# A change to a kernel

A Trainium2 kernel in raw Bass. Each change is traced through the code before it is run; then its result is given, and at the end why.

## The inputs

From the reference program:

~~~python
kernel_name = 'mk_metaformer_d2_conv_nchw256_c907f2'
~~~

The reference program's inputs, by name, type and shape:

~~~text
x: float32 [1, 256, 64, 64]
L0_conv_w_qkv: float32 [768, 256]
L0_conv_w_proj: float32 [256, 256]
L0_conv_temperature: float32 [8, 1, 1]
L0_ffn_router_w: float32 [8, 256]
L0_ffn_w1: float32 [8, 256, 256]
L0_ffn_b1: float32 [8, 256]
L0_ffn_w2: float32 [8, 256, 256]
L0_ffn_b2: float32 [8, 256]
L1_conv_theta_w: float32 [128, 256]
L1_conv_theta_b: float32 [128]
L1_conv_phi_w: float32 [128, 256]
L1_conv_phi_b: float32 [128]
L1_conv_g_w: float32 [128, 256]
L1_conv_g_b: float32 [128]
L1_conv_wz_w: float32 [256, 128]
L1_conv_wz_b: float32 [256]
L1_ffn_Wg: float32 [256, 8]
L1_ffn_bg: float32 [8]
L1_ffn_W1: float32 [8, 256, 1024]
L1_ffn_b1: float32 [8, 1024]
L1_ffn_W2: float32 [8, 1024, 256]
L1_ffn_b2: float32 [8, 256]
~~~

## The kernel

This version passes the check below. Parts that the changes do not touch are left out, as marked.

~~~python
from contextlib import ExitStack
import concourse.bass as bass
from concourse import mybir
F32 = mybir.dt.float32
F16 = mybir.dt.float16
BF16 = mybir.dt.bfloat16
I32 = mybir.dt.int32
ACT = mybir.ActivationFunctionType
ALU = mybir.AluOpType
AX = mybir.AxisListType
ds = bass.ds
P = 128
D = 256
KB = D // P
HW = 64
S = HW * HW
NT = S // P
# ... lines 18 to 24 left out
W_SCALE = 64.0
QK_SCALE = 64.0
# ... lines 27 to 29 left out
VN = 2 * DH + 1
V_LO = slice(0, DH)
V_HI = slice(DH, 2 * DH)
GROUP = 2
# ... lines 34 to 62 left out
def make_qkv(nc, x_dram, w_dram, temp_dram, ident32, ident16, xc, wn, tau, qk, vs):
# ... lines 64 to 70 left out
    with ctx:
        sb = lambda name, shape, dt=F32: ctx.enter_context(nc.sbuf_tensor("qkv_" + name, shape, dt))
        ps = lambda name, shape: ctx.enter_context(nc.psum_tensor("qkv_" + name, shape, F32))
# ... lines 74 to 134 left out
        def _(act):
# ... lines 136 to 140 left out
            def root(g):
                act.wait_ge(gathered, g + 1)
                c = slice(g * GT, (g + 1) * GT)
                act.activation(sd[:, c], mv[:, c, 1], ACT.Sqrt, bias=eps[:, 0:1]).then_inc(rooted, 1)
# ... lines 145 to 183 left out
        def _(dve):
# ... lines 185 to 200 left out
            def scales(g):
                c = slice(g * GT, (g + 1) * GT)
                dve.wait_ge(rooted, g + 1)
                dve.reciprocal(rstd[:, c], sd[:, c]).then_inc(scaled, 1)
                dve.wait_ge(scaled, 2 * g + 1)
                dve.tensor_scalar(rstd_w[:, c], rstd[:, c], 1.0 / W_SCALE, None, ALU.mult).then_inc(scaled, 1)
            def values_low(g):
                for i in range(GT):
                    t = g * GT + i
                    dve.wait_ge(v_high, t + 1)
                    dve.scalar_tensor_tensor(out=vs[:, t, :, V_LO], in0=by_head(pv[t % NV][:, 0:D]),
                                             scalar=rstd_w[:, t:t + 1], in1=vs[:, t, :, V_HI], op0=ALU.mult,
                                             op1=ALU.subtract).then_inc(v_low, 1)
# ... lines 214 to 234 left out
            dve.tensor_reduce(wmean[:, :], wn[:, :, :], AX.X, ALU.add).then_inc(w_step, 1)
# ... lines 236 to 238 left out
            for m in range(MO):
                dve.tensor_scalar(wn[:, m, :], wn[:, m, :], wmean[:, m:m + 1], None, ALU.add).then_inc(w_cent, 1)
            for n, (k, m0, m1) in enumerate(W_PARTS):
                dve.wait_ge(w_high, n + 1)
                c = slice(m0 * P, m1 * P)
                dve.scalar_tensor_tensor(out=wl[:, k, c], in0=pt[n % 2][:, 0:(m1 - m0) * P], scalar=W_SCALE,
                                         in1=wh[:, k, c], op0=ALU.mult, op1=ALU.subtract).then_inc(w_low, 1)
# ... lines 246 to 258 left out
        def _(pool):
# ... lines 260 to 264 left out
            def heads_low(g):
                for i in range(GT):
                    to = halves(g * GT + i)
# ... lines 268 to 280 left out
        def _(pe):
            def turn(g):
                pe.wait_ge(xl_ready, g + 1)
                for n in range(g * GT // 2, (g + 1) * GT // 2):
                    if n >= 2:
                        pe.wait_ge(counted, 2 * (n - 1))
                    for t in (2 * n, 2 * n + 1):
                        for k in range(KB):
                            to = pt[n % 2][:, t % 2 * D + k * P:t % 2 * D + (k + 1) * P]
# ... lines 290 to 322 left out
def attention(nc, qk, vs, tau, ident16, aout, sorted_rows):
    ctx = ExitStack()
    with ctx:
        sb = lambda name, shape, dt: ctx.enter_context(nc.sbuf_tensor(name, shape, dt))
        ps = lambda name, shape, dt=F32: ctx.enter_context(nc.psum_tensor(name, shape, dt))
# ... lines 328 to 383 left out
        def _(pool):
            def add_halves(c):
                pool.wait_ge(rec_ready, c + 1)
                pool.tensor_tensor(osum[:, :, :], osb[:, :, 0:DH], osb[:, :, DH:2 * DH], ALU.add).then_inc(sum_step, 1)
            def divide(c):
                pool.wait_ge(sum_step, c + 1)
                image = aout[:, :, :].rearrange("p k (r h d) -> p (k r) h d", h=HEADS, d=DH)
                pool.tensor_tensor(image[:, ds((c % NCH) * SPT, SPT), ds(c // NCH, 1), :].squeeze(2), osum[:, :, :],
                                   rec[:, :].unsqueeze(2).broadcast_to([P, SPT, DH]), ALU.mult).then_inc(osb_used, 1)
# ... lines 393 to 399 left out
            for i, g in enumerate(FULL):
                both = vs[:, g * GROUP + GROUP - 1, :, :]
# ... lines 402 to 414 left out
        def _(act):
# ... lines 416 to 430 left out
            def step(c, u, more, before=True):
                for g in range(NGRP):
# ... lines 433 to 435 left out
                    act.activation(prob[g % PBUF][:, :], scores[g % 2][:, :], ACT.Exp,
                                   scale=1.0 / (QK_SCALE * QK_SCALE)).then_inc(prob_ready, 1)
# ... lines 438 to 449 left out
        def _(sp):
# ... lines 451 to 453 left out
            def place(turn, u):
# ... lines 455 to 463 left out
            def zero_rows(c):
                for rows in sorted_rows:
                    sp.dma_start(rows[ds(c * P * ZROWS, P * ZROWS), :].rearrange("(a p) c -> p a c", p=P),
                                 zero[:, :, :].broadcast_to([P, ZROWS, RW])).then_inc(zeroed, 16)
# ... lines 468 to 478 left out
            def step(c, u, more):
                if more:
                    place(c + NCH, u)
# ... lines 482 to 488 left out
        def _(dve):
# ... lines 490 to 497 left out
            dve.tensor_scalar(shift[:, :], shift[:, :], -1.0, P_SHIFT * LN2, ALU.mult, ALU.add).then_inc(shift_ready, 1)
            dve.wait_ge(shift_ready, 3)
            dve.tensor_scalar(shift_rows[3 * DH:4 * DH, :, :], shift[3 * DH:4 * DH, :].unsqueeze(2)
                              .broadcast_to([DH, HEADS, CHUNK]), QK_SCALE, None, ALU.mult).then_inc(shift_set, 1)
# ... lines 502 to 504 left out
            def low(c, g):
# ... lines 506 to 508 left out
                dve.tensor_tensor(l[:, 0:n], p[:, 0:n], high(p)[:, 0:n], ALU.subtract).then_inc(low_ready, 1)
            def invert(c):
                dve.wait_ge(out_taken, c + 3)
                dve.reciprocal(rec[:, :], osb[:, :, 2 * DH]).then_inc(rec_ready, 1)
# ... lines 513 to 533 left out
        def _(pe):
# ... lines 535 to 546 left out
            def times_v(c, g, u):
                pe.wait_ge(low_ready, c * NGRP + g + 1)
                for i in range(GROUP):
                    if g in FULL and i == GROUP - 1:
                        v = vfull[:, FULL.index(g), ds(c // NCH, 1), :].squeeze(1)
                        for j in range(SPT):
                            cols = slice(i * CHUNK + j * P, i * CHUNK + (j + 1) * P)
                            last = pe.matmul(outp[:, u, j * VN + DH:(j + 1) * VN], prob[g % PBUF][:, cols], v,
                                             start=False, stop=False, skip_group_check=True)
                        continue
                    v = vs[:, g * GROUP + i, ds(c // NCH, 1), 0:VN].squeeze(1)
                    for j in range(SPT):
                        cols = slice(i * CHUNK + j * P, i * CHUNK + (j + 1) * P)
                        to = outp[:, u, j * VN:(j + 1) * VN]
                        pe.matmul(to, high(prob[g % PBUF])[:, cols], v, start=(g == 0 and i == 0 and j == 0),
                                  stop=False, skip_group_check=True)
                        last = pe.matmul(to, plow[g % PBUF][:, cols], v, start=False,
                                         stop=(g == NGRP - 1 and i == GROUP - 1), skip_group_check=True)
# ... lines 565 to 578 left out
            def step(c, u, more):
                for g in range(NGRP):
                    n = g + LOOK
                    if n == NGRP and more:
                        pe.wait_ge(placed[u], (c - u) // 2 * PLACE + PLACE + 16)
                    if n < NGRP or more:
# ... lines 585 to 589 left out
                    if g == 1 and more:
                        turn(c + NCH, u)
            pairs_of_chunks(pe, step)
E_N = 8
TOP = 2
ET = P
REGION = S
MAXT = (TOP * S + E_N * (ET - 1)) // ET
SROWS = E_N * REGION + P
NR = 4
RW = D + 1 + NR
SPARE = TOP * S
# ... lines 602 to 608 stand in the diff
    ctx = ExitStack()
    with ctx:
        sb = lambda n, shape, dt: ctx.enter_context(nc.sbuf_tensor(name + n, shape, dt))
        wn = [sb(f"wn{i}", [P, rows // P, cols], F32) for i, (_, rows, cols, _, _) in enumerate(weights)]
        wt = [sb(f"wt{i}", [P, cols // P, rows], F32) for i, (_, rows, cols, _, _) in enumerate(weights)]
        pt = [ctx.enter_context(nc.psum_tensor(name + f"pt{i}", [P, 512], F32)) for i in range(N)]
        w_in = [semaphore(nc, name + f"w_in{i}") for i in range(N)]
        turned = semaphore(nc, name + "turned")
        scaled = semaphore(nc, name + "scaled")
# ... lines 618 to 621 left out
        def _(sp):
            for i, (w_dram, _, _, _, _) in enumerate(weights):
                sp.dma_start(wn[i][:, :, :], w_dram.rearrange("(m p) c -> p m c", p=P)).then_inc(w_in[i], 16)
        @block.tensor
        def _(pe):
            for i, (_, rows, cols, _, _) in enumerate(weights):
# ... lines 628 to 634 left out
        def _(dve):
            for i, (_, rows, cols, _, _) in enumerate(weights):
                dve.wait_ge(turned, i + 1)
                dve.tensor_scalar(wt[i][:, :, :], pt[i][:, 0:rows * cols // P].rearrange("p (k r) -> p k r", r=rows),
                                  W_SCALE, None, ALU.mult).then_inc(scaled, 1)
            for i, (_, _, _, high, _) in enumerate(weights):
                dve.wait_ge(scaled, i + 1)
                dve.tensor_copy(high, wt[i][:, :, :]).then_inc(high_ready, 1)
            for i, (_, _, _, high, low) in enumerate(weights):
                dve.wait_ge(high_ready, i + 1)
                dve.tensor_tensor(low, wt[i][:, :, :], high, ALU.subtract).then_inc(low_ready, 1)
            dve.wait_ge(low_ready, N)
def project_attention(nc, x_dram, w_dram, aout, ident32, tok, stats):
    ctx = ExitStack()
    with ctx:
        sb = lambda name, shape, dt: ctx.enter_context(nc.sbuf_tensor(name, shape, dt))
        ps = lambda name, shape: ctx.enter_context(nc.psum_tensor(name, shape, F32))
# ... lines 652 to 690 left out
        def _(dve):
            for q in range(AQ):
                dve.wait_ge(ah_ready, q + 1)
                dve.tensor_tensor(al[:, :, q * AC:(q + 1) * AC], aout[:, :, q * AC:(q + 1) * AC],
                                  ah[:, :, q * AC:(q + 1) * AC], ALU.subtract).then_inc(al_ready, 1)
            dve.sem_inc(summed, 2)
            with dve.Fori(0, NG // 2) as it:
                for u in range(2 * GT):
# ... lines 699 to 702 left out
                    dve.scalar_tensor_tensor(out=t, in0=pp[u % 2][:, 0:D], scalar=1.0 / W_SCALE, in1=t,
                                             op0=ALU.mult, op1=ALU.add).then_inc(summed, 1)
# ... lines 705 to 728 left out
def make_routing_constants(nc, below, ones, steps, first, tile_no, tok2, base):
    made = semaphore(nc, "rc_set")
    with nc.sbuf_tensor("rc_regions", [P, E_N], F32) as regions, nc.Block() as block:
        @block.gpsimd
        def _(pool):
# ... lines 734 to 737 left out
            pool.affine_select(out=below[:, :], in_=ones[:, :], compare_op=ALU.is_gt, fill=0.0, base=0,
# ... lines 739 to 743 left out
            pool.iota(first[:, :], pattern=[[-1, E_N]], base=E_N, channel_multiplier=0,
# ... lines 745 to 747 left out
            pool.iota(tok2[:, :], pattern=[[TOP * P, NT]], base=0, channel_multiplier=TOP,
                      allow_small_or_imprecise_dtypes=True).then_inc(made, 1)
            pool.wait_ge(made, 8)
def dispatch(nc, name, tok, stats, F, by_probs, add_norm, gate_dram, gate_by_expert, gate_bias_dram, w1_dram, b1_dram,
             w2_dram, w1, w2, b1t, consts, weights, tile_expert, tile_row, tile_code, sorted_dram, ident16, ident32):
    below, ones, steps, first, tile_no, tok2, base = consts
# ... lines 754 to 756 left out
    with ctx:
        sb = lambda n, shape, dt=F32: ctx.enter_context(nc.sbuf_tensor(name + n, shape, dt))
        ps = lambda n, shape, dt=F32: ctx.enter_context(nc.psum_tensor(name + n, shape, dt))
        sem = lambda n: semaphore(nc, name + n)
        A = [P, G, E_N]
# ... lines 762 to 767 left out
        gates = sb("gates", [P, KB, 2 * E_N], F16)
        bias = sb("bias", [P, E_N])
        b1n = sb("b1n", [E_N * NF, P])
        xn = [sb(f"xn{u}", [P, D]) for u in range(NX)]
        xt = [sb(f"xt{u}", [P, 2 * KB, P], F16) for u in range(2)]
        rows = sb("rows", [P, RING, RW])
        halves = rows[:, :, :].bitcast(F16)
        tails = rows[:, :, D:RW]
        val = sb("val", A)
        tmp = sb("tmp", A)
        hot = sb("hot", [P, TOP, G, E_N])
        mask = sb("mask", A, F16)
        prod = sb("prod", [P, TOP, G, E_N])
        r = sb("r", [P, G])
        best = sb("best", [P, TOP, G])
        code = sb("code", [P, TOP, G])
        place = sb("place", [P, TOP, G])
        slots = [sb(f"slots{u}", [P, TOP, G], I32) for u in range(2)]
        seen = [sb(f"seen{u}", [P, E_N], F16) for u in range(2)]
        more = sb("more", [P, E_N])
# ... lines 788 to 797 left out
        pl = [ps(f"pl{u}", [P, G, 2 * E_N]) for u in range(2)]
        pr = ps("pr", [P, 512])
# ... lines 800 to 815 left out
        multiplied = sem("multiplied")
        step = sem("step")
        exped = sem("exped")
        ranked = sem("ranked")
        totalled = sem("totalled")
        slots_ready = sem("slots_ready")
        sent = [sem(f"sent{i}") for i in range(RING)]
# ... lines 823 to 827 left out
        for e in range(E_N):
            kn = WC // F if F < WC else 1
            for k in range(0, KB, kn):
                parts.append((w1_dram[e].rearrange("(k p) f -> p k f", p=P)[:, k:k + kn, :], w1[:, e, 0, k:k + kn, :],
                              w1[:, e, 1, k:k + kn, :], F))
            nn = WC // D
            for n in range(0, NF, nn):
                parts.append((w2_dram[e].rearrange("(n p) d -> p n d", p=P)[:, n:n + nn, :], w2[:, 0, e, n:n + nn, :],
                              w2[:, 1, e, n:n + nn, :], D))
# ... lines 837 to 845 stand in the diff
                src = gate_dram.rearrange("e (k p) -> p k e", p=P) if gate_by_expert else \
                    gate_dram.rearrange("(k p) e -> p k e", p=P)
                for k in range(KB):
                    sp.dma_start(gate[:, k, :], src[:, k, :]).then_inc(gate_in, 16)
            if gate_bias_dram is not None:
                sp.dma_start(bias[:, :], gate_bias_dram.partition_broadcast(P)).then_inc(gate_in, 16)
            sp.dma_start(b1n[:, :], b1_dram.rearrange("e (n p) -> (e n) p", p=P)).then_inc(b_in, 16)
            for i, (src, hi, lo, width) in enumerate(parts):
                if i >= 3:
                    sp.wait_ge(w_split, i - 2)
                sp.dma_start(wide(i), src).then_inc(w_in[i % 3], 16)
        marks = {}
        @block.vector
        def _(dve):
            n = 0
            def link(ins):
                nonlocal n
                n += 1
# ... lines 864 to 872 stand in the diff
                if t >= RING:
                    dve.wait_ge(sent[t % RING], 16 * TOP * (t // RING))
                dve.tensor_copy(row[:, 0:D], xn[t % NX][:, :]).then_inc(hi_ready, 1)
                if add_norm:
                    dve.tensor_tensor(tok[:, t, :], tok[:, t, :], xn[t % NX][:, :], ALU.add)
                dve.wait_ge(hi_ready, t + 1)
                dve.tensor_tensor(row[:, D:2 * D], xn[t % NX][:, :], row[:, 0:D], ALU.subtract).then_inc(kept, 1)
            def low(i):
                src, hi, lo, width = parts[i]
# ... lines 882 to 940 stand in the diff
                OV = [P, E_N, S // ET]
                link(dve.tensor_tensor(over[:, :, :], cnt[:, :].unsqueeze(2).broadcast_to(OV),
                                       steps[:, :].unsqueeze(1).broadcast_to(OV), ALU.is_gt))
                link(dve.tensor_reduce(tiles[:, :], over[:, :, :], AX.X, ALU.add))
                link(dve.tensor_copy(stops[0][:, :], tiles[:, :]))
                b, d = 0, 1
                while d < E_N:
                    dve.tensor_copy(stops[1 - b][:, 0:d], stops[b][:, 0:d])
                    link(dve.tensor_tensor(stops[1 - b][:, d:E_N], stops[b][:, d:E_N], stops[b][:, 0:E_N - d], ALU.add))
                    b, d = 1 - b, 2 * d
                OW = [P, MAXT, E_N]
                link(dve.tensor_tensor(past[:, :, :], tile_no[:, :].unsqueeze(2).broadcast_to(OW),
                                       stops[b][:, :].unsqueeze(1).broadcast_to(OW), ALU.is_ge))
                link(dve.tensor_reduce(owner[:, :], past[:, :, :], AX.X, ALU.add))
                link(dve.tensor_tensor(past[:, :, :], past[:, :, :], tiles[:, :].unsqueeze(1).broadcast_to(OW), ALU.mult))
                link(dve.tensor_reduce(begin[:, :], past[:, :, :], AX.X, ALU.add))
                dve.tensor_scalar(tile_expert[:, :], owner[:, :], float(E_N - 1), None, ALU.min)
                dve.tensor_scalar(tile_code[:, :], owner[:, :], -1.0, float(E_N), ALU.mult, ALU.add)
                link(dve.tensor_tensor(begin[:, :], tile_no[:, :], begin[:, :], ALU.subtract))
                link(dve.tensor_scalar(begin[:, :], begin[:, :], float(ET), None, ALU.mult))
                link(dve.scalar_tensor_tensor(out=begin[:, :], in0=owner[:, :], scalar=float(REGION), in1=begin[:, :],
                                              op0=ALU.mult, op1=ALU.add))
# ... lines 963 to 969 left out
            dve.reciprocal(rstd[:, :], sd[:, :]).then_inc(norm_step, 1)
# ... lines 971 to 974 left out
            dve.tensor_scalar(gate[:, :, :], gate[:, :, :], W_SCALE, None, ALU.mult).then_inc(gate_step, 1)
            if gate_bias_dram is not None:
                link(dve.tensor_scalar(bias[:, :], bias[:, :], W_SCALE, None, ALU.mult))
            dve.wait_ge(gate_step, 1)
            dve.tensor_copy(gates[:, :, 0:E_N], gate[:, :, :]).then_inc(gate_step, 1)
            dve.wait_ge(gate_step, 2)
            dve.tensor_tensor(gates[:, :, E_N:2 * E_N], gate[:, :, :], gates[:, :, 0:E_N], ALU.subtract
                              ).then_inc(gate_step, 1)
            for t in range(NT):
# ... lines 984 to 988 left out
                if t in route_after:
                    g = route_after[t]
                    route(g)
                    if g == NGR - 1:
                        tables()
                    for i in range(parts_before[g], parts_before[g + 1]):
                        low(i)
            dve.wait_ge(w_split, NP)
            dve.wait_ge(b_taken, 1)
        @block.scalar
        def _(act):
            def normed(t):
                if t >= NX:
                    act.wait_ge(kept, t - NX + 1)
                act.activation(xn[t % NX][:, :], tok[:, t, :], ACT.Identity, bias=shift[:, t:t + 1],
                               scale=rstd[:, t:t + 1]).then_inc(xn_ready, 1)
            def take(t):
                act.wait_ge(turned, t + 1)
                if t >= 2:
                    act.wait_ge(multiplied, t - 1)
                act.activation(xt[t % 2][:, :, :], px[t % 2][:, :, :], ACT.Copy).then_inc(xt_ready, 1)
            def high(i):
# ... lines 1011 to 1022 stand in the diff
            act.wait_ge(norm_step, 3)
            normed(0)
            normed(1)
            for t in range(NT):
                if t + 2 < NT:
                    normed(t + 2)
                take(t)
                if t + 1 in route_after and t + 1 < NT - 1:
                    g = route_after[t + 1]
                    weigh(g)
                    for i in range(parts_before[g], parts_before[g + 1]):
                        high(i)
            g = route_after[NT - 1]
            weigh(g)
            for i in range(parts_before[g], parts_before[g + 1]):
                high(i)
        @block.tensor
        def _(pe):
            def turn(t):
                pe.wait_ge(kept, t + 1)
                if t >= 2:
                    pe.wait_ge(xt_ready, t - 1)
                for q in range(2 * KB):
                    last = pe.transpose(px[t % 2][:, q, :], halves[:, t % RING, q * P:(q + 1) * P], ident16[:, :])
# ... lines 1047 to 1063 stand in the diff
                pe.matmul(to(0), ones[:, :], every(seen[g % 2][:, :], G), start=False, stop=False, skip_group_check=True)
                pe.matmul(to(0), ones[:, :], every(base[:, :], G), start=False, stop=True, skip_group_check=True
                          ).then_inc(ranked, 1)
            pe.wait_ge(b_in, 16)
            pe.transpose(pb[:, 0:E_N * NF], b1n[:, :], ident32[0:E_N * NF, 0:E_N * NF]).then_inc(b_turned, 1)
            pe.wait_ge(gate_step, 3)
            turn(0)
            for t in range(NT):
                if t + 1 < NT:
                    turn(t + 1)
                mult(t)
                if t + 1 in route_after and t + 1 < NT - 1:
                    rank(route_after[t + 1])
            rank(NGR - 1)
            pe.wait_ge(step, marks[NGR - 1, "seen"])
            pe.matmul(pt[:, 0:E_N], ones[:, :], seen[NGR % 2][:, :], start=True, stop=True).then_inc(totalled, 1)
# ... lines 1080 to 1088 stand in the diff
                pool.wait_ge(sent[s], 16 * TOP * (NT // RING))
def experts(nc, name, F, w1, w2, b1t, b2_dram, sorted_dram, y_dram, tile_expert, tile_row, tile_code, ident16):
    NF = F // P
    NQ = NF // 2
    NX = NY = NR if NF < 4 else 2
    U = 2 * NR
    ctx = ExitStack()
    with ctx:
        sb = lambda n, shape, dt: ctx.enter_context(nc.sbuf_tensor(name + n, shape, dt))
        ps = lambda n, shape, dt=F32: ctx.enter_context(nc.psum_tensor(name + n, shape, dt))
# ... lines 1099 to 1103 left out
        b1c = [sb(f"b1c{u}", [P, NF], F32) for u in range(NR)]
# ... lines 1105 to 1112 left out
        py = [ps(f"py{u}", [P, 512]) for u in range(2)]
# ... lines 1114 to 1159 left out
        def _(pe):
# ... lines 1161 to 1167 left out
            def first(i, u):
# ... lines 1169 to 1182 left out
            def second(i, u):
                e = expert_of(pe, reg, i)
                pe.wait_ge(y_taken, i + 1)
                to = py[u % 2][:, 0:D]
                for f in range(NF):
# ... lines 1188 to 1190 left out
                    pe.matmul(to, hh[u % 2][:, f, :], wh_e, start=(f == 0), stop=False)
                    pe.matmul(to, hl[u % 2][:, f, :], wh_e, start=False, stop=False)
                    last = pe.matmul(to, hh[u % 2][:, f, :], w2l[:, ds(e, 1), f, :].squeeze(1), start=False,
                                     stop=(f == NF - 1))
                last.then_inc(y_ready, 1)
            def step(i, u, it, left):
                if left > 1:
                    turn(i + 2, u + 2, it)
                if left > 0:
                    first(i + 1, u + 1)
# ... lines 1201 to 1204 left out
            first(0, 0)
            pipelined(pe, step)
        @block.scalar
        def _(act):
# ... lines 1209 to 1211 left out
            def gelus(i, u):
                act.wait_ge(aimed, i + 1 + NX)
                for j in range(NQ):
# ... lines 1215 to 1217 left out
                    for h in range(2):
                        f = 2 * j + h
                        last = act.activation(hf[b][:, h, :], ph[b][:, h * ET:(h + 1) * ET], ACT.Gelu,
                                              bias=b1c[u % NR][:, f:f + 1], scale=1.0 / W_SCALE)
# ... lines 1222 to 1236 left out
        def _(dve):
# ... lines 1238 to 1250 left out
            def halve(i, u):
                dve.wait_ge(y_ready, i + 1)
                for j in range(NQ + 1):
# ... lines 1254 to 1257 left out
                    if j:
                        k = j - 1
                        dve.wait_ge(hh_ready, i * NQ + k + 1)
                        dve.tensor_tensor(hl[u % 2][:, 2 * k:2 * k + 2, :], hf[(u * NQ + k) % 4][:, :, :],
                                          hh[u % 2][:, 2 * k:2 * k + 2, :], ALU.subtract).then_inc(hl_ready, 1)
# ... lines 1263 to 1286 left out
        def _(pool):
            def step(i, u, it, left):
# ... lines 1289 to 1291 left out
                to = bass.IndirectOffsetOnAxis(ap=dest[u % U][:, 0:1], axis=0)
# ... lines 1293 to 1297 left out
def combine_experts(nc, name, tok, weights, y_dram, ident32, out_dram):
# ... lines 1299 to 1302 left out
    with ctx:
        got = [ctx.enter_context(nc.sbuf_tensor(name + f"got{b}", [P, GC, TOP * D], F32)) for b in range(NB)]
        outc = ctx.enter_context(nc.sbuf_tensor(name + "outc", [P, KB, S], F32))
        pt = [ctx.enter_context(nc.psum_tensor(name + f"pt{u}", [P, KB, 256], F32)) for u in range(2)]
# ... lines 1307 to 1313 left out
        def fetch(eng, q):
            if q >= NB:
                eng.wait_ge(added, TOP * GC * (q - NB + 1))
            eng.dma_start(got[q % NB][:, :, :], src[:, q * GC:(q + 1) * GC, :]).then_inc(arrived[q % NB], 16)
        @block.vector
        def _(dve):
            for t in range(NT):
                if t % GC == 0:
                    dve.wait_ge(arrived[t // GC % NB], 16 * (t // GC // NB + 1))
                for c in range(TOP):
                    if t or c:
                        dve.wait_ge(added, TOP * t + c)
                    dve.scalar_tensor_tensor(out=tok[:, t, :], in0=got[t // GC % NB][:, t % GC, c * D:(c + 1) * D],
                                             scalar=weights[c][:, t:t + 1], in1=tok[:, t, :], op0=ALU.mult,
                                             op1=ALU.add).then_inc(added, 1)
        @block.tensor
        def _(pe):
            for n in range(PAIRS):
                pe.wait_ge(added, 2 * TOP * (n + 1))
# ... lines 1333 to 1378 left out
def layer1_start(nc, tok, shares, y_dram, theta_w, phi_w, g_w, wz_w, tb_dram, pb_dram, gb_dram, ident32, wh, wl,
# ... lines 1380 to 1386 left out
    with ctx:
        sb = lambda n, shape, dt=F32: ctx.enter_context(nc.sbuf_tensor("ls_" + n, shape, dt))
        ps = lambda n, shape: ctx.enter_context(nc.psum_tensor("ls_" + n, shape, F32))
# ... lines 1390 to 1449 left out
        def _(sp):
            for q in range(NG):
                if q >= NB:
                    sp.wait_ge(added, TOP * GT * (q - NB + 1))
                sp.dma_start(got[q % NB][:, :, :], src[:, q * GT:(q + 1) * GT, :]).then_inc(arrived[q % NB], 16)
        @block.scalar
        def _(act):
# ... lines 1457 to 1460 left out
            def normed(t):
                if t >= NXN:
                    act.wait_ge(turned, t - NXN + 1)
                act.activation(xn[t % NXN][:, :], tok[:, t, :], ACT.Identity, bias=shift[:, t:t + 1],
                               scale=rstd[:, t:t + 1]).then_inc(xn_ready, 1)
                act.activation(tok[:, t, :], tok[:, t, :], ACT.Identity, bias=shift[:, t:t + 1],
                               scale=rstd1[:, t:t + 1])
# ... lines 1468 to 1480 left out
            def keys_high(m):
                act.wait_ge(k_ready, 2 * m + 2)
                act.activation(kh[:, pair(m)], keys_in(m), ACT.Copy, scale=1.0 / W_SCALE).then_inc(kh_ready, 1)
# ... lines 1484 to 1491 left out
            for i in range(2):
                act.activation(flat(wh[:, 2 * i:2 * i + 2, :]), pw[i][:, :], ACT.Copy, scale=W_SCALE).then_inc(w_high, 1)
            act.wait_ge(b_in, 48)
            act.activation(bh[:, :], brow[:, :], ACT.Copy, scale=W_SCALE).then_inc(w_high, 1)
# ... lines 1496 to 1514 left out
        def _(dve):
            def combine(q):
                dve.wait_ge(arrived[q % NB], 16 * (q // NB + 1))
                for c in range(TOP):
                    for i in range(GT):
                        t = q * GT + i
                        if c:
                            dve.wait_ge(added, q * TOP * GT + i + 1)
                        dve.scalar_tensor_tensor(out=tok[:, t, :], in0=got[q % NB][:, i, c * D:(c + 1) * D],
                                                 scalar=shares[c][:, t:t + 1], in1=tok[:, t, :], op0=ALU.mult,
                                                 op1=ALU.add).then_inc(added, 1)
                for i in range(GT):
                    t = q * GT + i
                    dve.wait_ge(added, q * TOP * GT + GT + i + 1)
# ... lines 1529 to 1534 left out
            def scales(q):
                c = slice(q * GT, (q + 1) * GT)
                dve.wait_ge(rooted, q + 1)
                dve.reciprocal(rstd[:, c], sd[:, c]).then_inc(scaled, 1)
# ... lines 1539 to 1541 left out
                dve.tensor_scalar(rstd1[:, c], rstd[:, c], 1.0, None, ALU.add).then_inc(scaled, 1)
            def lows(q):
                for i in range(GT):
# ... lines 1545 to 1549 left out
                    dve.tensor_reduce(xp[:, :, t * R32:(t + 1) * R32], image, AX.XY, ALU.max).then_inc(pooled, 1)
            def queries_low(j):
                dve.wait_ge(qh_ready, j + 1)
                dve.scalar_tensor_tensor(out=queries(ql, j), in0=pth[j % 2][:, :], scalar=1.0 / W_SCALE,
                                         in1=queries(qh, j), op0=ALU.mult, op1=ALU.subtract).then_inc(ql_ready, 1)
# ... lines 1555 to 1558 left out
            def keys_low(m):
                dve.wait_ge(kh_ready, 2 * m + 2)
                dve.scalar_tensor_tensor(out=kl[:, pair(m)], in0=keys_in(m), scalar=1.0 / W_SCALE,
                                         in1=kh[:, pair(m)], op0=ALU.mult, op1=ALU.subtract).then_inc(kl_ready, 1)
# ... lines 1563 to 1567 left out
            for q in range(NG + 2):
                if q < NG:
                    combine(q)
                if q == 0:
# ... lines 1572 to 1577 left out
                    dve.scalar_tensor_tensor(out=bl[:, :], in0=brow[:, :], scalar=W_SCALE, in1=bh[:, :], op0=ALU.mult,
                                             op1=ALU.subtract).then_inc(w_low, 1)
# ... lines 1580 to 1592 left out
        def _(pe):
# ... lines 1594 to 1605 left out
            bias = lambda b, i: b[0:1, i * C1:(i + 1) * C1]
# ... lines 1607 to 1618 left out
            def keys(q):
# ... lines 1620 to 1627 left out
                summed(values_in(m)[:, q % 2, :], [x for k in range(KB) for x in
                       ((xph[:, k, c], piece(wh, 2, k)), (xpl[:, k, c], piece(wh, 2, k)), (xph[:, k, c], piece(wl, 2, k)))]
                       + [(ones[0:1, 0:P], bias(b, 2)) for b in (bh, bl)]).then_inc(k_ready, 1)
# ... lines 1631 to 1652 left out
def nonlocal_attention(nc, qh, ql, kh, kl, gh, gl, zw, zb_dram, ident32, tok, stats):
    ctx = ExitStack()
    with ctx:
        sb = lambda n, shape, dt=F32: ctx.enter_context(nc.sbuf_tensor("na_" + n, shape, dt))
        ps = lambda n, shape: ctx.enter_context(nc.psum_tensor("na_" + n, shape, F32))
# ... lines 1658 to 1688 left out
        U = 4
# ... lines 1690 to 1697 left out
        def _(pe):
            def scores(r, u):
# ... lines 1700 to 1702 left out
                for m in range(2):
                    c = slice(m * 512, (m + 1) * 512)
                    to = score[u % 2][:, c]
# ... lines 1706 to 1716 left out
            def times_g(r, u):
                pe.wait_ge(lo_ready, r + 2)
                pe.wait_ge(m3_step, r * 2 + 1)
                for m in range(MT):
                    c = slice(m * P, (m + 1) * P)
                    to = outp[:, 0:C1]
# ... lines 1723 to 1726 left out
            def project(r, u):
                pe.wait_ge(m3_ready, r + 5)
                pe.wait_ge(added, r + 1)
                to = proj[:, 0:D]
                pe.matmul(to, m3h[u % 2][:, :], zw[0], start=True, stop=False)
                pe.matmul(to, m3h[u % 2][:, :], zw[1], start=False, stop=False)
                pe.matmul(to, m3l[u % 2][:, :], zw[0], start=False, stop=True).then_inc(z_ready, 1)
# ... lines 1734 to 1776 left out
        def _(dve):
            def maxima(r, u):
                dve.wait_ge(s_ready, r + 1)
                dve.tensor_reduce(negmax[u % 4][:, :], score[u % 2][:, :], AX.X, ALU.max, negate=True).then_inc(max_ready, 1)
            def low(r, u):
                dve.wait_ge(hi_ready, r + 1)
                dve.tensor_tensor(ptl[u % 2][:, :], turned[:, :], pth[u % 2][:, :], ALU.subtract).then_inc(lo_ready, 1)
            def image(r, u):
                dve.wait_ge(o_ready, r + 3)
                dve.wait_ge(m3_ready, r + 3)
                dve.reciprocal(rec[:, :], den[u % 4][:, :]).then_inc(m3_step, 1)
                dve.wait_ge(m3_step, r * 2 + 2)
                dve.tensor_scalar(m3[u % 2][:, :], outp[:, 0:C1], rec[:, 0:1], None, ALU.mult).then_inc(m3_step, 1)
            def add(r, u):
# ... lines 1791 to 1793 left out
                dve.scalar_tensor_tensor(out=t, in0=proj[:, 0:D], scalar=1.0 / W_SCALE, in1=t, op0=ALU.mult,
                                         op1=ALU.add).then_inc(added, 1)
# ... lines 1796 to 1816 left out
        def _(pool):
            def split(r, u):
# ... lines 1819 to 1823 left out
                pool.tensor_tensor(m3l[u % 2][:, :], m3[u % 2][:, :], m3h[u % 2][:, :], ALU.subtract).then_inc(m3_ready, 1)
            def bias(r):
                t = tok[:, ds(r, 1), :].squeeze(1)
                pool.tensor_tensor(t, t, zbias[:, :], ALU.add).then_inc(biased, 1)
# ... lines 1828 to 1852 left out
def build(nc, x, w_qkv, w_proj, temperature, router_w, w1_0, b1_0, w2_0, b2_0, theta_w, theta_b, phi_w, phi_b,
# ... lines 1854 to 1858 left out
    with ctx:
# ... lines 1860 to 1862 left out
        below = sb("below", [P, P], F16)
        ones = sb("ones", [P, P], F16)
        steps = sb("steps", [P, S // ET], F32)
        first = sb("first", [P, E_N], F32)
        stats = sb("stats", [P, NT, 6], F32)
        tile_no = sb("tile_no", [P, MAXT], F32)
        tok2 = sb("tok2", [P, NT], F32)
# ... lines 1870 to 1916 left out
~~~

## The check

Each version is built for the chip and then run in the instruction-level simulator with its race detector on. The run must end, and the outputs must be finite and agree with the reference within bounds. A version can fail by a data race, a semaphore race, a deadlock, NaN or inf, wrong values, a read of memory that it has not written, or a refusal by the build. The simulator fills memory that was never written with NaN and refuses most reads of bytes that still belong to an earlier tile.

## Change 1, to the kernel above

~~~diff
--- before.py
+++ after.py
@@ -602,7 +602,8 @@
 YROWS = SPARE + 2 * NR * P
 BIG = 1e30
 G = 8
-NGR = NT // G
+GROUPS = ((0, 4), (4, 4), (8, 8), (16, 8), (24, 4), (28, 4))
+NGR = len(GROUPS)
 RING = 2 * G
 def turn_and_split_weights(nc, name, weights, ident32):
     N = len(weights)
@@ -837,9 +838,10 @@
         NP = len(parts)
         wide = lambda i: stg[i % 3][:, :].rearrange("p (a b) -> p a b", b=parts[i][3])
         LEAD = 3
-        route_after = {min(g * G + G - 1 + LEAD, NT - 1): g for g in range(NGR)}
-        early = NP * 5 // (4 * 8)
-        parts_before = [0] + [min(NP, early * (g + 1)) for g in range(NGR - 1)] + [NP]
+        route_after = {min(t0 + n - 1 + LEAD, NT - 1): g for g, (t0, n) in enumerate(GROUPS)}
+        group_of = {t: g for g, (t0, n) in enumerate(GROUPS) for t in range(t0, t0 + n)}
+        done_by = lambda g: GROUPS[g][0] + GROUPS[g][1]
+        parts_before = [0] + [NP * 5 * done_by(g) // (8 * NT) for g in range(NGR - 1)] + [NP]
         @block.sync
         def _(sp):
             with nc.allow_non_contiguous_dma(reason="the gate's few weights"):
@@ -864,9 +866,9 @@
                 ins.then_inc(step, 1)
                 dve.wait_ge(step, n)
                 return n
-            per_tile = lambda x: x.unsqueeze(2).broadcast_to(A)
-            per_expert = lambda x: x[:, :].unsqueeze(1).broadcast_to(A)
-            both = lambda x: x.unsqueeze(1).broadcast_to([P, TOP, G, E_N])
+            per_tile = lambda x, n: x.unsqueeze(2).broadcast_to([P, n, E_N])
+            per_expert = lambda x, n: x[:, :].unsqueeze(1).broadcast_to([P, n, E_N])
+            both = lambda x, n: x.unsqueeze(1).broadcast_to([P, TOP, n, E_N])
             def prepare(t):
                 row = halves[:, t % RING, :]
                 dve.wait_ge(xn_ready, t + 1)
@@ -882,59 +884,60 @@
                 dve.wait_ge(w_high, i + 1)
                 dve.scalar_tensor_tensor(out=lo, in0=wide(i), scalar=W_SCALE, in1=hi, op0=ALU.mult, op1=ALU.subtract
                                          ).then_inc(w_split, 1)
-            def choose(i):
-                link(dve.tensor_reduce(best[:, i, :], val[:, :, :], AX.X, ALU.max))
-                link(dve.tensor_tensor(tmp[:, :, :], val[:, :, :], per_tile(best[:, i, :]), ALU.is_equal))
-                link(dve.tensor_tensor(tmp[:, :, :], tmp[:, :, :], per_expert(first), ALU.mult))
-                link(dve.tensor_reduce(code[:, i, :], tmp[:, :, :], AX.X, ALU.max))
-                link(dve.tensor_tensor(hot[:, i, :, :], per_expert(first), per_tile(code[:, i, :]), ALU.is_equal))
+            def choose(i, n):
+                link(dve.tensor_reduce(best[:, i, 0:n], val[:, 0:n, :], AX.X, ALU.max))
+                link(dve.tensor_tensor(tmp[:, 0:n, :], val[:, 0:n, :], per_tile(best[:, i, 0:n], n), ALU.is_equal))
+                link(dve.tensor_tensor(tmp[:, 0:n, :], tmp[:, 0:n, :], per_expert(first, n), ALU.mult))
+                link(dve.tensor_reduce(code[:, i, 0:n], tmp[:, 0:n, :], AX.X, ALU.max))
+                link(dve.tensor_tensor(hot[:, i, 0:n, :], per_expert(first, n), per_tile(code[:, i, 0:n], n), ALU.is_equal))
             def route(g):
-                dve.wait_ge(multiplied, G * (g + 1))
-                a, b = pl[g % 2][:, :, 0:E_N], pl[g % 2][:, :, E_N:2 * E_N]
-                link(dve.tensor_copy(tmp[:, :, :], b))
-                link(dve.tensor_tensor(val[:, :, :], a, tmp[:, :, :], ALU.add))
+                t0, n = GROUPS[g]
+                dve.wait_ge(multiplied, done_by(g))
+                a, b = pl[g % 2][:, 0:n, 0:E_N], pl[g % 2][:, 0:n, E_N:2 * E_N]
+                link(dve.tensor_copy(tmp[:, 0:n, :], b))
+                link(dve.tensor_tensor(val[:, 0:n, :], a, tmp[:, 0:n, :], ALU.add))
                 if gate_bias_dram is not None:
-                    link(dve.tensor_tensor(val[:, :, :], val[:, :, :], per_expert(bias), ALU.add))
+                    link(dve.tensor_tensor(val[:, 0:n, :], val[:, 0:n, :], per_expert(bias, n), ALU.add))
                 if by_probs:
-                    link(dve.tensor_reduce(r[:, :], val[:, :, :], AX.X, ALU.max))
-                    marks[g, "shifted"] = link(dve.tensor_tensor(val[:, :, :], val[:, :, :], per_tile(r[:, :]),
+                    link(dve.tensor_reduce(r[:, 0:n], val[:, 0:n, :], AX.X, ALU.max))
+                    marks[g, "shifted"] = link(dve.tensor_tensor(val[:, 0:n, :], val[:, 0:n, :], per_tile(r[:, 0:n], n),
                                                                  ALU.subtract))
                     dve.wait_ge(exped, g + 1)
-                    link(dve.tensor_reduce(r[:, :], val[:, :, :], AX.X, ALU.add))
-                    link(dve.reciprocal(r[:, :], r[:, :]))
-                    link(dve.tensor_tensor(val[:, :, :], val[:, :, :], per_tile(r[:, :]), ALU.mult))
-                choose(0)
-                link(dve.scalar_tensor_tensor(out=val[:, :, :], in0=hot[:, 0, :, :], scalar=-BIG, in1=val[:, :, :],
+                    link(dve.tensor_reduce(r[:, 0:n], val[:, 0:n, :], AX.X, ALU.add))
+                    link(dve.reciprocal(r[:, 0:n], r[:, 0:n]))
+                    link(dve.tensor_tensor(val[:, 0:n, :], val[:, 0:n, :], per_tile(r[:, 0:n], n), ALU.mult))
+                choose(0, n)
+                link(dve.scalar_tensor_tensor(out=val[:, 0:n, :], in0=hot[:, 0, 0:n, :], scalar=-BIG, in1=val[:, 0:n, :],
                                               op0=ALU.mult, op1=ALU.add))
-                choose(1)
-                marks[g, "mask"] = link(dve.tensor_tensor(mask[:, :, :], hot[:, 0, :, :], hot[:, 1, :, :], ALU.add))
-                t0, s0 = g * G, g * G % RING
-                w = [weights[i][:, t0:t0 + G] for i in range(TOP)]
+                choose(1, n)
+                marks[g, "mask"] = link(dve.tensor_tensor(mask[:, 0:n, :], hot[:, 0, 0:n, :], hot[:, 1, 0:n, :], ALU.add))
+                s0 = t0 % RING
+                w = [weights[i][:, t0:t0 + n] for i in range(TOP)]
                 if by_probs:
-                    link(dve.tensor_tensor(r[:, :], best[:, 0, :], best[:, 1, :], ALU.add))
-                    link(dve.tensor_scalar(r[:, :], r[:, :], 1e-12, None, ALU.max))
-                    link(dve.reciprocal(r[:, :], r[:, :]))
-                    dve.tensor_tensor(w[0], best[:, 0, :], r[:, :], ALU.mult)
-                    dve.tensor_tensor(w[1], best[:, 1, :], r[:, :], ALU.mult)
+                    link(dve.tensor_tensor(r[:, 0:n], best[:, 0, 0:n], best[:, 1, 0:n], ALU.add))
+                    link(dve.tensor_scalar(r[:, 0:n], r[:, 0:n], 1e-12, None, ALU.max))
+                    link(dve.reciprocal(r[:, 0:n], r[:, 0:n]))
+                    dve.tensor_tensor(w[0], best[:, 0, 0:n], r[:, 0:n], ALU.mult)
+                    dve.tensor_tensor(w[1], best[:, 1, 0:n], r[:, 0:n], ALU.mult)
                 else:
-                    marks[g, "gap"] = link(dve.tensor_tensor(r[:, :], best[:, 1, :], best[:, 0, :], ALU.subtract))
-                dve.tensor_copy(tails[:, s0:s0 + G, 0], code[:, 0, :])
-                dve.tensor_copy(tails[:, s0:s0 + G, 1:1 + NR], tok2[:, t0:t0 + G].unsqueeze(2).broadcast_to([P, G, NR]))
-                link(dve.tensor_reduce(more[:, :], mask[:, :, :].rearrange("p t e -> p e t"), AX.X, ALU.add))
+                    marks[g, "gap"] = link(dve.tensor_tensor(r[:, 0:n], best[:, 1, 0:n], best[:, 0, 0:n], ALU.subtract))
+                dve.tensor_copy(tails[:, s0:s0 + n, 0], code[:, 0, 0:n])
+                dve.tensor_copy(tails[:, s0:s0 + n, 1:1 + NR], tok2[:, t0:t0 + n].unsqueeze(2).broadcast_to([P, n, NR]))
+                link(dve.tensor_reduce(more[:, :], mask[:, 0:n, :].rearrange("p t e -> p e t"), AX.X, ALU.add))
                 marks[g, "seen"] = link(dve.tensor_tensor(seen[1 - g % 2][:, :], seen[g % 2][:, :], more[:, :], ALU.add))
                 dve.wait_ge(ranked, g + 1)
-                link(dve.tensor_tensor(prod[:, :, :, :], both(pr[:, 0:G * E_N].rearrange("p (t e) -> p t e", e=E_N)),
-                                       hot[:, :, :, :], ALU.mult))
-                link(dve.tensor_reduce(place[:, :, :], prod[:, :, :, :], AX.X, ALU.add))
+                link(dve.tensor_tensor(prod[:, :, 0:n, :], both(pr[:, 0:n * E_N].rearrange("p (t e) -> p t e", e=E_N), n),
+                                       hot[:, :, 0:n, :], ALU.mult))
+                link(dve.tensor_reduce(place[:, :, 0:n], prod[:, :, 0:n, :], AX.X, ALU.add))
                 if g >= 2:
-                    for t in range(t0 - RING, t0 - RING + G):
+                    for t in range(GROUPS[g - 2][0], done_by(g - 2)):
                         dve.wait_ge(sent[t % RING], 16 * TOP * (t // RING + 1))
-                dve.tensor_copy(slots[g % 2][:, :, :], place[:, :, :]).then_inc(slots_ready, 1)
+                dve.tensor_copy(slots[g % 2][:, :, 0:n], place[:, :, 0:n]).then_inc(slots_ready, 1)
                 if not by_probs:
                     dve.wait_ge(exped, g + 1)
-                    link(dve.tensor_scalar(w[0], r[:, :], 1.0, None, ALU.add))
+                    link(dve.tensor_scalar(w[0], r[:, 0:n], 1.0, None, ALU.add))
                     link(dve.reciprocal(w[0], w[0]))
-                    link(dve.tensor_tensor(w[1], w[0], r[:, :], ALU.mult))
+                    link(dve.tensor_tensor(w[1], w[0], r[:, 0:n], ALU.mult))
             def tables():
                 dve.wait_ge(totalled, 1)
                 link(dve.tensor_copy(cnt[:, :], pt[:, 0:E_N]))
@@ -1011,12 +1014,13 @@
                 act.wait_ge(w_in[i % 3], 16 * (i // 3 + 1))
                 act.activation(parts[i][1], wide(i), ACT.Copy, scale=W_SCALE).then_inc(w_high, 1)
             def weigh(g):
+                n = GROUPS[g][1]
                 if by_probs:
                     act.wait_ge(step, marks[g, "shifted"])
-                    act.activation(val[:, :, :], val[:, :, :], ACT.Exp, scale=1.0 / W_SCALE).then_inc(exped, 1)
+                    act.activation(val[:, 0:n, :], val[:, 0:n, :], ACT.Exp, scale=1.0 / W_SCALE).then_inc(exped, 1)
                 else:
                     act.wait_ge(step, marks[g, "gap"])
-                    act.activation(r[:, :], r[:, :], ACT.Exp, scale=1.0 / W_SCALE).then_inc(exped, 1)
+                    act.activation(r[:, 0:n], r[:, 0:n], ACT.Exp, scale=1.0 / W_SCALE).then_inc(exped, 1)
             act.wait_ge(eps_set, 1)
             act.wait_ge(norm_step, 1)
             act.activation(sd[:, :], mv[:, :, 1], ACT.Sqrt, bias=eps[:, 0:1]).then_inc(rooted, 1)
@@ -1047,17 +1051,19 @@
                 last.then_inc(turned, 1)
             def mult(t):
                 pe.wait_ge(xt_ready, t + 1)
-                if t % G == 0 and t >= 2 * G:
-                    pe.wait_ge(slots_ready, t // G - 1)
+                g = group_of[t]
+                if t == GROUPS[g][0] and g >= 2:
+                    pe.wait_ge(slots_ready, g - 1)
                 for q in range(2 * KB):
-                    last = pe.matmul(pl[t // G % 2][:, t % G, :], xt[t % 2][:, q, :], gates[:, q % KB, :],
+                    last = pe.matmul(pl[g % 2][:, t - GROUPS[g][0], :], xt[t % 2][:, q, :], gates[:, q % KB, :],
                                      start=(q == 0), stop=(q == 2 * KB - 1))
                 last.then_inc(multiplied, 1)
             def rank(g):
                 pe.wait_ge(step, marks[g, "mask"])
                 every = lambda x, k: x.unsqueeze(1).broadcast_to([P, k, E_N])
+                G = GROUPS[g][1]
                 to = lambda t: pr[:, t * E_N:G * E_N].rearrange("p (t e) -> p t e", e=E_N)
-                pe.matmul(to(0), below[:, :], mask[:, :, :], start=True, stop=False, skip_group_check=True)
+                pe.matmul(to(0), below[:, :], mask[:, 0:G, :], start=True, stop=False, skip_group_check=True)
                 for t in range(G - 1):
                     pe.matmul(to(t + 1), ones[:, :], every(mask[:, t, :], G - 1 - t), start=False, stop=False,
                               skip_group_check=True)
@@ -1080,9 +1086,11 @@
         @block.gpsimd
         def _(pool):
             for t in range(NT):
-                pool.wait_ge(slots_ready, t // G + 1)
+                g = group_of[t]
+                at = t - GROUPS[g][0]
+                pool.wait_ge(slots_ready, g + 1)
                 for i in range(TOP):
-                    to = bass.IndirectOffsetOnAxis(ap=slots[t // G % 2][:, i, t % G:t % G + 1], axis=0)
+                    to = bass.IndirectOffsetOnAxis(ap=slots[g % 2][:, i, at:at + 1], axis=0)
                     pool.indirect_dma_start(out=sorted_dram, out_offset=to, in_=rows[:, t % RING, :], in_offset=None
                                             ).then_inc(sent[t % RING], 16)
             for s in range(RING):
~~~

### Trace

1. The diff, in order.
 - Constants: `GROUPS` holds six (start, length) pairs; `NGR` goes from 4 to 6; `G` stays 8 and still sizes the buffers, and `RING` stays 16.
 - `route_after`, `group_of`, `done_by` and `parts_before` set the schedule.
 - `per_tile`, `per_expert` and `both` take a length.
 - `choose` and `route` slice `val`, `tmp`, `hot`, `mask`, `prod`, `r`, `best`, `code`, `place`, `slots`, `pl` and `pr` to n. The `multiplied` and `sent` waits change.
 - `weigh` slices its Exp.
 - `mult` picks its `pl` buffer and `slots_ready` wait by group; `rank` uses a local `G`.
 - The gpsimd loop picks `slots` and its wait by group.

2. Schedule. `min(t0 + n - 1 + LEAD, NT - 1)` gives 6, 10, 18, 26, 30 and min(34, 31) = 31 for g = 0 to 5. The keys are distinct, so no group is lost. The scalar and tensor loops test `t + 1 < NT - 1`, which admits 6, 10, 18, 26 and 30. Group 5 is handled after each loop by `route_after[NT - 1]` and `rank(NGR - 1)`. Every group has one weigh, one rank and one route, in ascending order. `done_by` gives 4, 8, 16, 24, 28, 32.

3. `parts_before` has 1 + 5 + 1 = 7 entries, so `parts_before[g + 1]` reaches index 6 for g = 5. The middle entries are NP·20//256, 40, 80, 120 and 140 over 256: rising and at most NP. Each part is therefore visited once, in order, by both `high` and `low`. Can the staging ring of 3 lock? `high(i)` needs the load of part i, which needs `w_split` at i − 2, a low of an earlier part. The scalar engine issues `weigh(g)` before the highs of g, and DVE issues `route(g)` before the lows of g. DVE thus gets its `exped` before any high can block, and then the two alternate. No cycle.

4. Does the early group 0 lock the engines? DVE at t = 6 runs `route(0)`, which waits `multiplied` 4, `exped` 1 and `ranked` 1. PE reaches `rank(0)` at the end of its t = 5, after `turn(6)` (kept 7) and `mult(5)`. The body of DVE's loop before the route is left out (lines 984 to 988), but the old first group had the same relation: route at 10, rank after `turn(10)` and `mult(9)`. The new distances are equal at 6, 10, 18, 26 and 30. Scalar at t = 5 runs `normed(7)`, `take(5)` (turned 6, multiplied 4) and `weigh(0)`; `mult(0..3)` precede and need nothing from route. `weigh(0)` waits on a mark that DVE passes before its `exped` wait. Closed.

5. End trips. DVE at t = 30 runs `route(4)`: multiplied 28, rank(4) after PE's `turn(30)` and `mult(29)`. It then waits for lows, whose highs sit at the end of scalar's t = 29. At t = 31 `route(5)` waits `multiplied` 32; PE's t = 30 and 31 trips give turn(31), mult(30), mult(31), then `rank(5)`. `route(4)` ended before, so nothing points back.

6. The `pl` buffers. Groups 0, 2, 4 use `pl[0]`, groups 1, 3, 5 use `pl[1]`. `if t == GROUPS[g][0] and g >= 2: pe.wait_ge(slots_ready, g - 1)`: mult(8) waits 1, mult(16) waits 2, mult(24) waits 3, mult(28) waits 4. slots_ready at g − 1 means `route(g - 2)` has long read its `pl`. Does mult(28) wait for something later than it? slots_ready 4 is route(3) at DVE t = 26, whose rank(3) follows mult(25). It comes before. The index `t - GROUPS[g][0]` is at most 7. DVE reads only 0:n, all written by the `multiplied` count. Tile 8 to 15 fill all eight rows of `pl[0]` before route(2) reads 8.

7. Is `pl` of one group read while PE writes the other's bank? The two are separate tensors, and group g + 1 was already multiplied during route(g) with the same alternation. The change brings in no new pair of tensors. Same-buffer overlap is closed by step 6.

8. `slots` and `sent`. `route(g)` waits for tiles of group g − 2: g = 2 waits sent[0..3] ≥ 32; g = 3 sent[4..7] ≥ 32; g = 4 sent[8..15] ≥ 32; g = 5 sent[0..7] ≥ 64. The Trainium skill's DMA page says that only the full 16 per DMA means its data has landed, and that DMAs sharing a semaphore can mix their counts. Each `sent[s]` here gets two DMAs per tile, and each wait asks for the sum of all issued. Could tile t + 16 add early? At g = 2 tile 16 belongs to group 3, whose sends need slots_ready 4, which comes later on DVE. At g = 4 tile 24 needs slots_ready 5, which this very route gives after the wait. So no mix.

9. The row ring. `prepare(16)` needs sent[0] = 32, from group 0, routed at 6; prepare(20) needs group 1, routed at 10; prepare(24) needs group 2, routed at 18, as before. If the hidden lines run prepare a little ahead, group 0 is now earlier and groups 1 and 2 unchanged. `s0 = t0 % RING` is 0, 4, 8, 0, 8, 12; s0 + n ends at 4, 8, 16, 8, 12, 16, inside the ring. Tails at s0 are rewritten only after `prepare` of those tiles has waited on the older sends.

10. gpsimd loop: `slots_ready` at g + 1 and column `at` below n, so it reads only columns written by `slots[g % 2][:, :, 0:n]`. Tile 4 reads slots[1] column 0; tile 31 reads slots[1] column 3. The final wait of 64 still holds: each ring slot sends twice.

11. `rank`. The local `G` is assigned before `to` or any use, and `every` takes k. With G = 4, `to(0)` is pr[:, 0:32] and `mask[:, 0:4, :]` is 32 columns. The loop runs t = 0, 1, 2 with k = 3, 2, 1, so shapes match. The first matmul has `start=True` and covers all columns the rest add to, which fits the PSUM page of the Trainium skill: bits cleared over the bank, then accumulation where set. DVE's read of `pr[:, 0:n * E_N]` follows `ranked`, and the next rank waits for the next "mask" mark, later on DVE.

12. `seen`: rank(g) reads seen[g % 2], and route(g) writes seen[1 − g % 2], last read by rank(g − 1), already waited on. After g = 5 the total is in seen[0], and `seen[NGR % 2]` is seen[0]. Ranks add over groups of any size, so the places are unchanged.

13. Sliced operands. `hot[:, :, 0:4, :]` has free steps 64, 8, 1: three free dims at most, or two once the inner pair merges. `both(pr…)` is [2, 4, 8] with a zero step, three at most. Does that exceed the form that the DVE page calls three 3-D patterns? Three fit, counted as free dims. The reduce of `prod[:, :, 0:4, :]` to [2, 4] is also at most three, over the innermost. `mask` as p e t is two. `tok2` is broadcast to [P, n, 4], matching the tails. `w` has n columns. Only one PSUM tensor is an input in each op.

14. `weigh` uses the same n; `val` and `r` are not rewritten until DVE passes `exped` g + 1. In the branch without `by_probs`, `w[0]` and `w[1]` read r[:, 0:n] after that wait. Marks are filled by the vector block before the scalar and tensor blocks trace.

15. Weighing: nothing fails. The riskiest access is the reuse of `slots` and `pl` across unequal groups; `for t in range(GROUPS[g - 2][0], done_by(g - 2))` and `pe.wait_ge(slots_ready, g - 1)` close it. Residual risk lies in the left-out body of DVE's tile loop and in the builder's handling of the unmerged patterns. The forecast is a pass.

Verdict before the run: it passes the check (chance of passing: 88 in 100).

### Result

The version passed the check. It also gave the right result on a Trainium2 chip.

## Why change 1 passed

A near version read memory that it had not written, or went out of bounds:

~~~text
RuntimeError: Attempt to read data for sbuf tensor m0dval (id: 93) accessed memory that's potentially conflicting with
  - qk (line 1884, 
~~~

From that version to this one:

~~~diff
--- before.py
+++ after.py
@@ -1015,10 +1015,11 @@
                 act.activation(parts[i][1], wide(i), ACT.Copy, scale=W_SCALE).then_inc(w_high, 1)
             def weigh(g):
+                n = GROUPS[g][1]
                 if by_probs:
                     act.wait_ge(step, marks[g, "shifted"])
-                    act.activation(val[:, :, :], val[:, :, :], ACT.Exp, scale=1.0 / W_SCALE).then_inc(exped, 1)
+                    act.activation(val[:, 0:n, :], val[:, 0:n, :], ACT.Exp, scale=1.0 / W_SCALE).then_inc(exped, 1)
                 else:
                     act.wait_ge(step, marks[g, "gap"])
-                    act.activation(r[:, :], r[:, :], ACT.Exp, scale=1.0 / W_SCALE).then_inc(exped, 1)
+                    act.activation(r[:, 0:n], r[:, 0:n], ACT.Exp, scale=1.0 / W_SCALE).then_inc(exped, 1)
             act.wait_ge(eps_set, 1)
             act.wait_ge(norm_step, 1)
~~~

`GROUPS` starts with `(0, 4)`, while `val` keeps shape `A = [P, G, E_N]` with `G` at 8. In the first route the vector engine writes only `val[:, 0:n, :]`, so with n = 4 rows 4 to 7 have no earlier writer in the printed code. Every later use in `route` and `choose` is cut to `0:n`, and so is the Exp on the scalar engine: `act.activation(val[:, 0:n, :], val[:, 0:n, :], ACT.Exp, ...)` with `n = GROUPS[g][1]`. It waits for `marks[g, "shifted"]`, so it reads exactly what the vector engine has written.

The near version differs only in `weigh`, where Exp took `val[:, :, :]`. Its message names `m0dval` conflicting with `qk`: the tail of `val` still holds bytes of the earlier `qk` tensor. The message does not name the instruction, but of the lines that differ only this Exp, in the `by_probs` branch, touches `val`, and the first group is the first to run it. The deciding rule is the check's own: most reads of bytes that still belong to an earlier tile are refused, this Exp's among them.

The same cut on `r[:, 0:n]` guards the other branch, whose uncut form has no separate result (not run). On a chip the extra rows would likely be harmless, since `route` uses only `0:n` and group `(8, 8)` rewrites all eight rows first (not run).

The trace in hindsight. The trace reached the pass, but only partly for the deciding reason. Step 14 holds the deciding fact, "`weigh` uses the same n", yet tests it for rewriting, not for rows 4 to 7 that nobody had written. Step 15 then ranks reuse of `slots` and `pl` as riskiest; the near run shows the width of the Exp read was the place that broke. The schedule, the `sent` totals of 32 and 64 and the ring positions recount correctly. Step 7 shows two tensors and leans on the earlier alternation. Steps 4 and 9 rested on the left-out tile loop. The run settles, for this build, the deadlock doubts and the builder's acceptance of the sliced patterns; the chip gave the right result.

To carry over. When a change makes groups shorter than the buffers sized for them, check that every engine's read of such a buffer, in-place activations on another engine included, is cut to the length written for that group.
